# A change to a kernel

A Trainium2 kernel in raw Bass. Each change is traced through the code before it is run; then its result is given, and at the end why.

## The inputs

From the reference program:

~~~python
kernel_name = 'mk_decoder_preln_d1_seqx_r4_d37e57'
~~~

The reference program's inputs, by name, type and shape:

~~~text
x: float32 [4, 1024, 256]
ctx_1024: float32 [4, 77, 256]
L0_attn_time_decay: float32 [64]
L0_attn_time_first: float32 [64]
L0_attn_W_key: float32 [64, 256]
L0_attn_W_value: float32 [64, 256]
L0_attn_W_output: float32 [256, 64]
L0_attn_W_shift: float32 [256, 256]
L0_attn_shift_gate: float32 [256]
L0_attn_ln_w: float32 [256]
L0_attn_ln_b: float32 [256]
L0_xattn_wq: float32 [256, 256]
L0_xattn_bq: float32 [256]
L0_xattn_wk: float32 [256, 256]
L0_xattn_bk: float32 [256]
L0_xattn_wv: float32 [256, 256]
L0_xattn_bv: float32 [256]
L0_xattn_wo: float32 [256, 256]
L0_xattn_bo: float32 [256]
L0_ffn_Wg: float32 [16, 256]
L0_ffn_bg: float32 [16]
L0_ffn_Wgu: float32 [16, 256, 512]
L0_ffn_bgu: float32 [16, 512]
L0_ffn_Wd: float32 [16, 256, 256]
L0_ffn_bd: float32 [16, 256]
~~~

## The kernel

This version passes the check below. Parts that the changes do not touch are left out, as marked.

~~~python
from contextlib import ExitStack
import concourse.bass as bass
from concourse import mybir
ALU = mybir.AluOpType
ACT = mybir.ActivationFunctionType
AX = mybir.AxisListType
F32 = mybir.dt.float32
F16 = mybir.dt.float16
I32 = mybir.dt.int32
U32 = mybir.dt.uint32
ds = bass.ds
P = 128
D = 256
DC = D // P
B, T, KEYS = 4, 1024, 77
NTOK = B * T
TILES = NTOK // P
# ... lines 18 to 23 left out
NCH = -(-GK // P)
LAST = GK - (NCH - 1) * P
GT = 4
GTOK = GT * P
GROUPS = TILES // GT
NEXP, TOPK, E = 16, 2, 256
F = 2 * E
# ... lines 31 to 38 stand in the diff
GUS = XSC * WSC
ONE = 16.0
GDS = 2 * GUS
YS = GDS * WSC
ALPHA, LIMIT = 1.702, 7.0
YCH = 8
YT = TILES // YCH
# ... lines 46 to 63 left out
Q_ALL = Q_CTX + DC * B * KEYS
# ... lines 65 to 68 left out
assert A_PIECES + 2 * PIECES * (NTOK // 512 - 1) == NPIECE
A_ROOTS = 12
assert DC * F == 2 * PW and DC * E == PW
W_DOWN, LOW = 2 * 2 * PW, PW
# ... lines 73 to 79 stand in the diff
        def sb(name, shape, dt):
            return ctx.enter_context(nc.sbuf_tensor(name, shape, dt))
        def sem(name):
            return ctx.enter_context(nc.semaphore(name))
        X = sb("X", [P, TILES, D], F32)
        W16 = sb("W16", [P, NPIECE, 2, PW], F16)
        CST = sb("CST", [P, C_ALL], F32)
        KRAW = sb("KRAW", [P, 2, DC, B, KEYS], F16)
# ... lines 88 to 95 left out
        UP16 = sb("UP16", [P, P], F16)
        ON16 = sb("ON16", [P, P], F16)
        BEX = sb("BEX", [2 * NEXP, F + E], F16)
        TOK = sb("TOK", [P, TILES], I32)
# ... lines 100 to 110 stand in the diff
        def tiles(v):
            return v.rearrange("p (k d) -> p k d", k=16)
        def turned(v):
            return v.rearrange("p (c t) -> p c t", c=DC)
        def halves(v):
            return v.rearrange("p (h c t) -> p h c t", h=2, c=DC)
        TW = ar(8192, GTOK)
        ST = ar(8704, 2 * GTOK).rearrange("p (h t) -> p h t", h=2)
        PB = ar(0, NCH * GTOK).rearrange("p (n t) -> p n t", n=NCH)
        XQ = ar(2560, GT * D).rearrange("p (k d) -> p k d", k=GT)
        XQT = ar(3584, DC * GTOK).rearrange("p (c t) -> p c t", c=DC)
        X3, X3T = XQ, XQT
        QH = ar(4608, DC * GTOK, F16).rearrange("p (b c t) -> p b c t", b=2, c=DC)
# ... lines 124 to 130 stand in the diff
        CU = ar(2052, 2 * E).rearrange("p (b e) -> p b e", b=2)
        CGD = ar(2564, 2 * E).rearrange("p (b e) -> p b e", b=2)
        GH = ar(3076, E, F16).rearrange("p (b c t) -> p b c t", b=2, c=DC)
        GL = ar(3332, E, F16).rearrange("p (b c t) -> p b c t", b=2, c=DC)
        CY = ar(3588, 2 * D).rearrange("p (b e) -> p b e", b=2)
        PAD = ar(7400, ROW)
        OHT = ar(4614, P, F16)[:, 0:P]
        TAB = ar(4742, 2 * P, I32)
        PAIR = ar(5472, 2 * P)
        QUAD = ar(5728, P // 2, I32)
        RUNI = ar(4998, NEXP, I32)
# ... lines 142 to 154 stand in the diff
        VSB = spare(6, 1)[0:KEYS, 0:B * D].rearrange("p (b e) -> p b e", b=B)
        KTMP = spare(6, 1)[:, B * D:B * D + B * KEYS]
        BRAW = spare(7, 1)
        SCR = spare(7, 1)[:, F + E:]
        w2 = w_words[:, 8 * WEX // 2:8 * WEX // 2 + 2 * 16 * D]
        stat = w_words[:, 13 * WEX // 2 + B * D:14 * WEX // 2]
        STAT = stat[:, 0:192].rearrange("p (b k w) -> p b k w", b=2, k=16)
        MVA = stat[:, 192:256].rearrange("p (b k w) -> p b k w", b=2, k=16)
        XN = [tiles(ar(0, 16 * D)), tiles(w2[:, 0:16 * D])]
        XNT = [turned(ar(4096, 16 * D)), turned(w2[:, 16 * D:])]
        XST = [halves(ar(4096, 16 * D)), halves(w2[:, 16 * D:])]
        RS = sb("RS", [P, 2, 2, 16], F32)
        MVQ = sb("MVQ", [P, TILES, 2], F32)
        RSQ = sb("RSQ", [P, 2, TILES], F32)
# ... lines 169 to 173 left out
        MT = sb("MT", [2 * HEADS, GTOK], F16)
        LG = sb("LG", [P, GT, NEXP], F32)
        M8 = sb("M8", [P, GT, 8], F32)
        I8 = sb("I8", [P, GT, 8], U32)
# ... lines 178 to 184 stand in the diff
        def bank(i, n=1):
            return ctx.enter_context(nc.psum_tensor(f"bank{i}", [P, n * 512], F32))
        SC = [bank(0), bank(1)]
        MXP = bank(2, 2)
        NUM, DEN = bank(4), bank(5)
        WA, WB = bank(6), bank(7)
        WK = [WA, WB]
        MXB = MXP[:, :].rearrange("p (b n) -> p b n", b=2)
        TRA, SHA, KVA, OUA = [SC[0], SC[1]], [MXB[:, 0], MXB[:, 1]], [NUM, DEN], [WA, WB]
        LGP, UPP, ONP = MXB[:, 0, 320:384], MXB[:, 0, 384:448], MXB[:, 1, 384:448]
        MTP = [MXB[0:2 * HEADS, h, 320:448].bitcast(F16) for h in range(2)]
        XTP = [SC[0][:, 0:D].bitcast(F16), SC[1][:, 0:D].bitcast(F16)]
        GUP, GTP, YP = [MXB[:, 0], MXB[:, 1]], [NUM, DEN], [WA, WB]
        def cst_w(c0, n, c):
# ... lines 199 to 205 stand in the diff
        names += """a_stat a_aggr a_rs a_nrm a_turn a_ev a_sh a_xg a_xs a_stat2 a_aggr2 a_rs2 a_kv a_tanh a_exp
            a_wkv a_scan a_out a_x1 stq vaq rsq_r root_s""".split()
        names += """xq_r t_mm xqT_r q_mm qh_r ql_r mx_mm mx_r mh_s mh_r mt_mm mT_r sc_mm exp_r pv_mm rec_s at_r
            xb_r out_mm x2_r""".split()
# ... lines 210 to 224 stand in the diff
        ORDER = HALF_TILES[0] + HALF_TILES[1]
        x_t = x.rearrange("(i p) d -> p i d", p=P)
        out_t = out.rearrange("(i p) d -> p i d", p=P)
        def pads(eng, half):
            for e in range(half * NEXP // 2, (half + 1) * NEXP // 2):
                r = eng.value_load(RUNI[0:1, e:e + 1], min_val=0, max_val=XS_ROWS - P)
                eng.dma_start(xs_rows[ds(r, P), :], PAD).then_inc(s[f"pads{half}"], 16)
        @block.sync
        def _(sp):
            def xload(q):
                sp.dma_start(X[:, 8 * q:8 * q + 8, :], x_t[:, 8 * q:8 * q + 8, :]).then_inc(XIN[q], 16)
            xload(0)
            sp.dma_start(CST[:, :], cst).then_inc(s["cst_in"], 16)
# ... lines 238 to 240 left out
            sp.dma_start(KVC[:, 0:Q_ALL], kvc).then_inc(s["kvc_in"], 16)
            sp.dma_start(BRAW[0:2 * NEXP, 0:F + E], bexp).then_inc(s["bex_in"], 16)
            def wload(e, q, h):
                if not (isinstance(h, int) and h == 0):
                    sp.wait_ge(WIN[q], 16 * h)
                sp.dma_start(w_words[:, ds(e * (PIECES * PW), PIECES * PW)].rearrange("p (n w) -> p n w", w=PW),
                             wexp[ds(e * PIECES, PIECES)].rearrange("n p w -> p n w")).then_inc(WIN[q], 16)
# ... lines 248 to 250 left out
            sp.wait_ge(s["v_sb"], B)
            for b in range(B):
                for m in range(DC):
                    sp.dma_start(v_flat[b, m].rearrange("(h k) e -> k h e", k=KEYS),
                                 VSB[:, b, m * P:(m + 1) * P].rearrange("p (h e) -> p h e", h=HG))\
                        .then_inc(s["v_out"], 16)
            sp.wait_ge(s["v_out"], 16 * B * DC)
            def vload(b, first=False):
# ... lines 259 to 265 stand in the diff
            vload(0, True)
            sp.wait_ge(s["a_kv"], 4)
            sp.wait_ge(s["vaq"], 2)
            sp.wait_ge(s["ind_ready"], 1)
            sp.wait_ge(s["bex_ready"], 1)
# ... lines 271 to 280 stand in the diff
            sp.wait_ge(s["pads1"], 16 * (NEXP // 2))
            for q in range(2):
                sp.wait_ge(SCT[q], 16 * TOPK * TILES // 2)
            sp.wait_ge(s["c_cp"], 2)
            def load(n, q, first=False):
# ... lines 286 to 292 stand in the diff
            load(2, 0)
# ... lines 294 to 310 stand in the diff
            n1 = [0]
            def c1(ins):
                n1[0] += 1
                ins.then_inc(s["consts1"], 1)
            def sel(v, op, base, pattern, cm, fill=0.0):
                pool.wait_ge(s["consts1"], n1[0])
                c1(pool.affine_select(out=v, in_=v, compare_op=op, fill=fill, base=base, pattern=pattern,
                                      channel_multiplier=cm))
            c1(pool.memset(HALF[:, :], -0.5))
            c1(pool.memset(ID32[:, :], 0.0))
            sel(ID32[:, :], ALU.not_equal, 0, [[-1, P]], 1, 1.0)
            pool.wait_ge(s["consts1"], n1[0])
            c1(pool.tensor_copy(ID16[:, :], ID32[:, :]))
            assert n1[0] == 4
            def root(mv, rs, k, scale=1.0, alone=False):
                n = rs.shape[2]
                def step(i, ins):
                    ins.then_inc(s["root_s"], 1)
                    w = pool.wait_ge(s["root_s"], k * 3 + i)
                    if alone:
                        w.then_inc(s["pool_past"], 1)
                step(1, pool.tensor_scalar(rs[:, 0], mv[:, :, 1], EPS, 1.0 / (scale * scale), ALU.add, ALU.mult))
                step(2, pool.tensor_tensor(rs[:, 0], rs[:, 0], HALF[:, 0:n], ALU.pow))
                step(3, pool.tensor_tensor(rs[:, 1], rs[:, 0], mv[:, :, 0], ALU.mult))
                return pool.tensor_scalar(rs[:, 1], rs[:, 1], -1.0, 0.0, ALU.mult, ALU.add)
            c1(pool.memset(MK[:, :], 1.0))
            sel(MK[:, :], ALU.is_ge, 0, [[-HD, HG]], 1)
            sel(MK[:, :], ALU.is_ge, HD - 1, [[HD, HG]], -1)
            c1(pool.memset(MV[:, :, :, :, :].rearrange("p a b c d -> p (a b c d)"), 1.0))
# ... lines 340 to 342 left out
                sel(MV[:, :, v], ALU.is_ge, (KEYS - 1) - 2 * KEYS * v, [[-a, n] for a, n in pat], -1)
            c1(pool.memset(ON16[:, :], 1.0))
            c1(pool.memset(UP16[:, :], 1.0))
# ... lines 346 to 352 stand in the diff
            pool.wait_ge(s["consts1"], n1[0])
            c1(pool.tensor_scalar(ECAP[:, :], IOTA[:, :], float(CAP), 0.0, ALU.mult, ALU.add))
            pool.wait_ge(s["consts1"], n1[0])
# ... lines 356 to 374 left out
            def split(n, q):
                pool.wait_ge(s["w_hi"], n + 1).then_inc(s["pool_past"], 1)
                w = W16[:, ds(n, 1), :, :].rearrange("p a v w -> p (a v) w")
                pool.tensor_tensor(w[:, 1], STG[:, q], w[:, 0], ALU.subtract).then_inc(s["w_split"], 1)
            roots_2(1)
            def kcur(b, bp):
                if not (isinstance(b, int) and b < 2):
                    pool.wait_ge(s["sc_mm"], (b - 1) * (4 * NCH))
                for m in range(DC):
                    for v in range(2):
                        ins = pool.tensor_tensor(
                            KCUR[:, ds(bp, 1), m, v].rearrange("p a h k -> p (a h) k"),
                            KRAW[:, v, m, ds(b, 1), :].broadcast_to([P, HG, KEYS]),
# ... lines 388 to 395 left out
            pool.tensor_tensor(IND[:, :], IND[:, :], ind2, ALU.add).then_inc(s["ind_ready"], 1)
# ... lines 397 to 403 left out
            def add_bo(g):
                pool.wait_ge(s["xq_r"], 4 * g + 4)
                for j in range(GT):
                    xt = X[:, ds(g * GT + j, 1), :].rearrange("p a d -> p (a d)")
                    ins = pool.tensor_tensor(xt, xt, CST[:, C_BO:C_BO + D], ALU.add)
                ins.then_inc(s["xb_r"], 1)
            def root3(g):
                pool.wait_ge(s["va3"], g + 1).then_inc(s["pool_past"], 1)
                root(MVA3, RS3, g + A_ROOTS, XSC, True).then_inc(s["rs3_r"], 1)
            def low_rows(g, par):
                pool.wait_ge(s["hi_r"], g + 1)
                for j in range(GT):
                    hl = RB[:, par, j, 0:D].bitcast(F16).rearrange("p (v d) -> p v d", v=2)
                    ins = pool.tensor_tensor(hl[:, 1], X3[:, j, :], hl[:, 0], ALU.subtract)
                ins.then_inc(s["lo_r"], 1)
            def scatter(g, par):
                pool.wait_ge(s["lo_r"], g + 1).then_inc(s["pool_past"], 1)
                pool.wait_ge(s["slot_r"], g + 1).then_inc(s["pool_past"], 1)
                for j in range(GT):
                    for k in range(TOPK):
                        pool.indirect_dma_start(
                            xs_rows, bass.IndirectOffsetOnAxis(ap=SLOT[:, par, k, j:j + 1], axis=0),
                            RB[:, par, j, :], None, bounds_check=XS_ROWS - 1, oob_is_err=True)\
                            .then_inc(SCT[par], 16)
            def body(g, b, par, out=True, log=True, attn=True, nxt=True, nextk=None):
                if attn:
                    add_bo(g)
                if attn and nxt:
                    for k in range(PIECES):
                        split(g * (2 * PIECES) + (A_PIECES + k), k % 2)
                if out:
                    root3(g - 1)
                if log:
                    scatter(g - 2, par)
                if attn and nxt:
                    for k in range(PIECES, 2 * PIECES):
                        split(g * (2 * PIECES) + (A_PIECES + k), k % 2)
                if out:
                    low_rows(g - 1, 1 - par)
# ... lines 443 to 446 left out
            with pool.Fori(1, B - 1) as b:
                body(b * 2, b, 0, nextk=(b + 1) % 2)
                body(b * 2 + 1, b, 1)
            body(GROUPS - 2, B - 1, 0)
            body(GROUPS - 1, B - 1, 1, nxt=False)
# ... lines 452 to 494 stand in the diff
            act.activation(CST[:, C_GATE:C_GATE + D], CST[:, C_GATE:C_GATE + D], ACT.Tanh, scale=0.5)\
                .then_inc(s["gate_tanh"], 1)
            act.activation(SMALL[:, 0:1], CST[:, C_TD:C_TD + 1], ACT.Exp).then_inc(s["etf_exp"], 1)
            act.activation(SMALL[:, 1:2], CST[:, C_TF:C_TF + 1], ACT.Exp).then_inc(s["etf_exp"], 1)
            def whi(n, q, e_sem, loaded):
                act.wait_ge(e_sem, loaded).then_inc(s["act_past"], 1)
                if not (isinstance(n, int) and n < 2):
                    act.wait_ge(s["w_split"], n - 1).then_inc(s["act_past"], 1)
                act.activation(STG[:, q], w_words[:, ds(n * PW, PW)], ACT.Copy, scale=WSC).then_inc(s["w_scaled"], 1)
                act.wait_ge(s["w_scaled"], n + 1).then_inc(s["act_past"], 1)
                act.activation(W16[:, ds(n, 1), 0, :].rearrange("p a w -> p (a w)"), STG[:, q], ACT.Copy)\
                    .then_inc(s["w_hi"], 1)
            def norm_a(p, k, stage, n):
                src = X[:, 16 * p + k, :] if stage == 0 else XN[p][:, k, :]
                act.activation(XN[p][:, k, :], src, ACT.Identity, scale=RS[:, p, 0, n:n + 1],
                               bias=RS[:, p, 1, n:n + 1]).then_inc(s["a_nrm"], 1)
            def evac_a(u, dst):
                act.wait_ge(s["a_turn"], u + 1)
                act.activation(dst, TRA[u % 2][:, 0:D].rearrange("p (c t) -> p c t", c=DC), ACT.Copy)\
# ... lines 514 to 533 left out
            def wkv_exp(w):
# ... lines 535 to 537 left out
                act.activation(TW, KVA[0][:, :], ACT.Tanh, scale=0.5, bias=SMALL[:, 5:6]).then_inc(s["a_tanh"], 1)
                act.wait_ge(s["a_tanh"], w + 1)
                act.activation(TW, TW, ACT.Exp, scale=SMALL[:, 4:5], bias=SMALL[:, 4:5]).then_inc(s["a_exp"], 1)
            stage_1(0)
            stage_1(1)
            for m in range(DC):
                act.wait_ge(s["k_mm"], m + 1)
                act.wait_ge(s["small_ready"], 1)
                act.activation(KRAW[:, 0, m].rearrange("p b k -> p (b k)"), WK[m][:, 0:B * KEYS], ACT.Identity,
                               scale=0.25, bias=SMALL[:, 2 + m:3 + m]).then_inc(s["k_hi"], 1)
# ... lines 548 to 558 left out
            def norm_q(g, j, first=False):
# ... lines 560 to 565 left out
                act.activation(XQ[:, j, :], X[:, ds(g * GT + j, 1), :].rearrange("p a d -> p (a d)"), ACT.Identity,
                               scale=RSQ[:, 0, ds(g * GT + j, 1)], bias=RSQ[:, 1, ds(g * GT + j, 1)])\
                    .then_inc(s["xq_r"], 1)
            def evac_t(g):
                for r in range(2):
                    act.wait_ge(s["t_mm"], 2 * g + r + 1)
                    act.activation(XQT[:, :, 2 * r * P:2 * (r + 1) * P],
                                   WK[r][:, :].rearrange("p (j c t) -> p c j t", j=2, c=DC),
                                   ACT.Copy).then_inc(s["xqT_r"], 1)
# ... lines 575 to 597 left out
            def rows_hi(g, par, k):
                if not (isinstance(k, int) and k == 0):
                    act.wait_ge(SCT[par], k * (16 * TOPK * GT)).then_inc(s["act_past"], 1)
# ... lines 601 to 604 left out
            def evac_t3(g):
                for r in range(2):
                    act.wait_ge(s["t3_mm"], 2 * g + r + 1)
                    act.activation(X3T[:, :, 2 * r * P:2 * (r + 1) * P],
                                   WK[r][:, :].rearrange("p (j c t) -> p c j t", j=2, c=DC),
                                   ACT.Copy).then_inc(s["x3T_r"], 1)
            def pair_exp(g):
                act.wait_ge(s["rd_s"], g + 1)
                act.activation(RD[:, 1, :], RD[:, 0, :], ACT.Exp).then_inc(s["rd_e"], 1)
            def body(g, b, par, out=True, log=True, attn=True, nxt=True):
                first = isinstance(g, int) and g == 0
# ... lines 616 to 630 left out
                if out:
                    norm_3(g - 1)
                    rows_hi(g - 1, 1 - par, b - 1 + par)
                if nxt:
                    evac_q(g + 1, 1 - par)
# ... lines 636 to 655 left out
            with act.Fori(1, B - 1) as b:
                body(b * 2, b, 0)
                body(b * 2 + 1, b, 1)
            body(GROUPS - 2, B - 1, 0)
            body(GROUPS - 1, B - 1, 1, nxt=False)
            body(GROUPS, B, 0, attn=False, nxt=False)
            pair_exp(GROUPS - 1)
            def c_tanh(n, q):
                act.wait_ge(s["cg_r"], n + 1)
                act.activation(CT[:, q], CG[:, q], ACT.Tanh, scale=ALPHA / 2).then_inc(s["ctanh_r"], 1)
            def c_gh(n, q):
# ... lines 667 to 677 stand in the diff
            c_tanh(0, 0)
            c_tanh(1, 1)
            c_gh(0, 0)
            c_tanh(2, 0)
            c_gh(1, 1)
            c_y(0, 0, 0, True)
            c_tanh(3, 1)
            c_gh(2, 0)
            c_y(1, 1, 0, True)
            with act.Fori(0, (NSLOT - 5) // 2) as t:
                c_tanh(t * 2 + 4, 0)
                c_gh(t * 2 + 3, 1)
                c_y(t * 2 + 2, 0, t + 1)
                c_tanh(t * 2 + 5, 1)
                c_gh(t * 2 + 4, 0)
                c_y(t * 2 + 3, 1, t + 1)
            c_tanh(NSLOT - 1, 0)
            c_gh(NSLOT - 2, 1)
            c_y(NSLOT - 3, 0, (NSLOT - 3) // 2)
            c_gh(NSLOT - 1, 0)
            c_y(NSLOT - 2, 1, (NSLOT - 3) // 2)
            c_y(NSLOT - 1, 0, (NSLOT - 1) // 2)
        @block.tensor
        def _(pe):
# ... lines 702 to 784 left out
            pe.wait_ge(s["v_sb"], B)
# ... lines 786 to 803 left out
            def s1_turn(g):
                if isinstance(g, int) and g == 1:
                    pe.wait_ge(s["ql_r"], 2)
                elif not (isinstance(g, int) and g == 0):
                    pe.wait_ge(s["x2_r"], 2 * (g - 1))
# ... lines 809 to 833 left out
            def s2_scores(g, par, bp, m, c, units=iter(())):
# ... lines 835 to 850 left out
                pe.matmul(o, kh, QH[:, par, m], start=False, stop=True).then_inc(s["sc_mm"], 1)
# ... lines 852 to 943 left out
            pe.wait_ge(s["run_s"], 5 * (GROUPS - 1))
# ... lines 945 to 947 left out
            pe.wait_ge(s["run_s"], 5 * GROUPS)
# ... lines 949 to 956 left out
            def c_turn(n, q, t):
                pe.wait_ge(RINS[q], 16 * (t + 1))
# ... lines 959 to 983 left out
            def c_tg(n, q):
                pe.wait_ge(s["cgd_r"], n + 1)
                if not isinstance(n, int) or n >= 2:
                    pe.wait_ge(s["cgl_r"], n - 1)
                for c in range(DC):
                    mm = pe.transpose(GTP[q][:, c * P:(c + 1) * P], CGD[:, q, c * P:(c + 1) * P], ID32[:, :])
                mm.then_inc(s["ctg_mm"], 1)
            def c_down(n, q, e):
                if not isinstance(n, int) or n >= 2:
                    pe.wait_ge(s["cy_r"], n - 1)
                pe.wait_ge(s["cgl_r"], n + 1)
# ... lines 995 to 1001 left out
                mm.then_inc(s["cd_mm"], 1)
# ... lines 1003 to 1036 left out
        def _(dve):
# ... lines 1038 to 1061 left out
            def biases():
# ... lines 1063 to 1065 left out
                dve.tensor_scalar(br[:, F:F + E], br[:, F:F + E], YS / ONE, None, ALU.mult).then_inc(s["bex_s"], 1)
# ... lines 1067 to 1069 left out
                dve.tensor_tensor(br, br, BEX[:, :], ALU.subtract).then_inc(s["bex_s"], 1)
# ... lines 1071 to 1077 left out
                dve.scalar_tensor_tensor(out=BEX[:, :], in0=BEX[:, :], scalar=mhi, in1=br, op0=ALU.mult,
                                         op1=ALU.add).then_inc(s["bex_ready"], 1)
            def vcur(b):
                dve.wait_ge(s["v_in"], (b + 1) * (32 * DC))
                for m in range(DC):
                    for n in range(2):
                        rows, c0, c1 = (P, 0, NCH - 1) if n == 0 else (LAST, NCH - 1, NCH)
                        vf = VFLAT[0:rows, m, c0:c1, :]
                        nn = c1 - c0
                        ins = dve.tensor_tensor(
# ... lines 1088 to 1120 left out
            def recur(p, h):
                w = 2 * p + h
                dve.wait_ge(s["a_exp"], w + 1)
                dve.scalar_tensor_tensor(out=TW, in0=KVA[1][:, :], scalar=SMALL[:, 6:7], in1=TW,
                                         op0=ALU.add, op1=ALU.mult).then_inc(s["a_wkv"], 1)
# ... lines 1126 to 1133 left out
            def add_1(p, h):
                for r in range(4):
# ... lines 1136 to 1139 left out
                    dve.tensor_tensor(xt, xt, OUA[r % 2][:, :], ALU.add).then_inc(s["a_x1"], 1)
# ... lines 1141 to 1161 left out
            dve.tensor_scalar(gate, gate, -0.5, 0.5, ALU.mult, ALU.add).then_inc(s["wsh_done"], 1)
# ... lines 1163 to 1180 left out
            def s1_ql(g, par):
                for m in range(DC):
                    dve.wait_ge(s["qh_r"], 2 * g + m + 1)
                    dve.scalar_tensor_tensor(out=QL[:, par, m], in0=WK[m][:, :], scalar=CST[:, C_BQ + m:C_BQ + m + 1],
                                             in1=QH[:, par, m], op0=ALU.add, op1=ALU.subtract).then_inc(s["ql_r"], 1)
            def s1_max(g):
                for u in range(16):
                    j, m, half = u // 4, u // 2 % 2, u % 2
                    dve.wait_ge(s["mx_mm"], 16 * g + (u + 1))
                    dve.tensor_reduce(MX[:, j, m * HG + 4 * half:m * HG + 4 * half + 4],
                                      MXB[:, half, 0:GK // 2].rearrange("p (h k) -> p h k", k=KEYS),
                                      AX.X, ALU.max).then_inc(s["mx_r"], 1)
# ... lines 1193 to 1199 left out
            def s2_attn(g, m):
                dve.wait_ge(s["pv_mm"], 2 * g + (m + 1))
                dve.reciprocal(AT[:, m], DEN[:, :]).then_inc(s["rec_s"], 1)
                dve.wait_ge(s["rec_s"], 2 * g + (m + 1))
                dve.tensor_tensor(AT[:, m], AT[:, m], NUM[:, :], ALU.mult).then_inc(s["at_r"], 1)
            def s2_x2(g):
                for r in range(2):
# ... lines 1207 to 1209 left out
                    xt = X[:, ds(g * GT + 2 * r, 2), :].rearrange("p a d -> p (a d)")
                    dve.tensor_tensor(xt, xt, WK[r][:, :], ALU.add).then_inc(s["x2_r"], 1)
            def s3_stats(g):
                dve.wait_ge(s["x2_r"], 2 * g + 2).then_inc(s["dve_past"], 1)
                for j in range(GT):
                    ins = dve.bn_stats(STAT3[:, j, :], X[:, ds(g * GT + j, 1), :].rearrange("p a d -> p (a d)"))
                ins.then_inc(s["st3"], 1)
                dve.wait_ge(s["st3"], g + 1).then_inc(s["dve_past"], 1)
                if not (isinstance(g, int) and g == 0):
# ... lines 1219 to 1222 left out
            def s3_logits(g, par, k):
                dve.wait_ge(s["lg_mm"], g + 1)
                dve.scalar_tensor_tensor(
                    out=LG[:, :, :], in0=LGP.rearrange("p (j e) -> p j e", j=GT), scalar=1.0 / XSC,
                    in1=CST[:, C_BG:C_BG + NEXP].unsqueeze(1).broadcast_to([P, GT, NEXP]),
                    op0=ALU.mult, op1=ALU.add).then_inc(s["lg_r"], 1)
# ... lines 1229 to 1233 left out
                dve.tensor_tensor(RD[:, 0, :], M8[:, :, 1], M8[:, :, 0], ALU.subtract).then_inc(s["rd_s"], 1)
# ... lines 1235 to 1238 left out
                dve.tensor_copy(IF[:, :, :], I8[:, :, 0:TOPK]).then_inc(s["if_r"], 1)
                dve.wait_ge(s["if_r"], g + 1)
                for q in range(TOPK):
                    ins = dve.tensor_tensor(MS[:, q], IOTA[:, :].unsqueeze(1).broadcast_to([P, GT, NEXP]),
                                            IF[:, :, q:q + 1].broadcast_to([P, GT, NEXP]), ALU.is_equal)
                ins.then_inc(s["ms_s"], 1)
                dve.wait_ge(s["ms_s"], g + 1)
# ... lines 1246 to 1260 stand in the diff
                        .then_inc(s["run_s"], 1)
                    dve.wait_ge(s["run_s"], 5 * g + (j + 1))
                dve.tensor_tensor(LG[:, :, :], RUN[:, 0:GT, :], UPP.rearrange("p (j e) -> p j e", j=GT),
                                  ALU.add).then_inc(s["run_s"], 1)
                dve.wait_ge(s["run_s"], 5 * g + 5)
                dve.tensor_copy(RUN[:, 0, :], RUN[:, GT, :]).then_inc(s["pos_s"], 1)
                for q in range(TOPK):
                    ins = dve.tensor_tensor(MS[:, q], MS[:, q], LG[:, :, :], ALU.mult)
                ins.then_inc(s["sl_s"], 1)
                dve.wait_ge(s["sl_s"], g + 1)
                dve.tensor_reduce(SLF[:, :, :], MS[:, :, :, :], AX.X, ALU.add).then_inc(s["slf_s"], 1)
                dve.wait_ge(s["slf_s"], g + 1)
                dve.tensor_copy(SLOT[:, par], SLF[:, :, :]).then_inc(s["slot_r"], 1)
            def body(g, b, par, b1=None, out=True, log=True, attn=True, nxt=True):
                if log:
                    s3_logits(g - 2, par, b - 1)
# ... lines 1277 to 1279 left out
                if log:
                    s3_slots(g - 2, par)
                if attn:
                    s2_attn(g, 0)
                if nxt:
                    s1_ql(g + 1, 1 - par)
# ... lines 1286 to 1298 left out
            with dve.Fori(1, B - 1) as b:
# ... lines 1300 to 1306 left out
            dve.wait_ge(s["lo_r"], GROUPS)
            dve.wait_ge(s["pos_s"], GROUPS)
# ... lines 1309 to 1330 left out
            link(dve.tensor_scalar(j_in, j_in, float(P), None, ALU.mult))
            row = CW[:, 0, 1:2]
            link(dve.scalar_tensor_tensor(out=row, in0=ei, scalar=float(CAP), in1=j_in, op0=ALU.mult, op1=ALU.add))
            link(dve.tensor_scalar(row, row, float(NEXP * CAP), None, ALU.min))
            link(dve.tensor_scalar(CW[:, 0, 0:1], ei, float(NEXP - 1), None, ALU.min))
            link(dve.tensor_scalar(DIAG, ID16[:, :], CW[:, 0, 0:1], None, ALU.mult))
            for v in range(2):
                link(dve.tensor_scalar(CW[:, 8 + v], IOTA[:, :], CW[:, 0, 0:1], ONE, ALU.is_equal, ALU.mult))
            dve.wait_ge(s["c_mm"], 3)
            dve.tensor_copy(EXB, NUM[:, 0:P]).then_inc(s["eb_r"], 1)
# ... lines 1341 to 1344 left out
            dve.scalar_tensor_tensor(out=PAIR[0:1, P:P + P // 2], in0=odd[:, :, 1], scalar=float(NEXP),
                                     in1=odd[:, :, 0], op0=ALU.mult, op1=ALU.add)
            dve.scalar_tensor_tensor(out=PAIR[0:1, P + P // 2:2 * P - 1], in0=odd[:, 1:, 0], scalar=float(NEXP),
                                     in1=odd[:, 0:P // 2 - 1, 1], op0=ALU.mult, op1=ALU.add)\
                .then_inc(s["quad_s"], 1)
            dve.wait_ge(s["quad_s"], 2)
            dve.scalar_tensor_tensor(out=QUAD[0:1, 0:P // 2 - 2], in0=PAIR[0:1, P + P // 2 + 1:2 * P - 1],
                                     scalar=float(NEXP ** 2), in1=PAIR[0:1, P:P + P // 2 - 2],
                                     op0=ALU.mult, op1=ALU.add).then_inc(s["c_cp"], 1)
# ... lines 1354 to 1364 left out
            def c_glu(n, q):
                dve.wait_ge(s["ctanh_r"], n + 1)
                dve.scalar_tensor_tensor(out=CT[:, q], in0=CT[:, q], scalar=1.0, in1=CG[:, q],
                                         op0=ALU.add, op1=ALU.mult).then_inc(s["ct1_r"], 1)
                dve.wait_ge(s["ct1_r"], n + 1)
# ... lines 1370 to 1381 stand in the diff
            c_gate(1, 1)
            c_gl(0, 0)
            c_glu(1, 1)
            with dve.Fori(0, (NSLOT - 3) // 2) as t:
                c_xt(t * 2 + 3, 1)
# ... lines 1387 to 1409 stand in the diff
    from concourse.bass_utils import run_bass_kernel_spmd
    a = {k: np.asarray(v) for k, v in inputs.items()}
    def chunks(w):
# ... lines 1413 to 1428 left out
    ctx_t = a["ctx_1024"].reshape(B * KEYS, D).T
# ... lines 1430 to 1439 left out
    arrays = {"x": a["x"].reshape(NTOK, D), "cst": cst, "kvc": kvc, "wexp": wexp, "bexp": bexp}
    arrays = {f"in_{n}": np.ascontiguousarray(v) for n, v in arrays.items()}
    nc = bacc.Bacc("TRN2", target_bir_lowering=False, num_devices=1)
    args = [nc.dram_tensor(n, v.shape, mybir.dt.from_np(v.dtype), kind="ExternalInput").ap()
            for n, v in arrays.items()]
    args.append(nc.dram_tensor("out_0", (NTOK, D), F32, kind="ExternalOutput").ap())
    build_decoder(nc, *args)
    r = run_bass_kernel_spmd(nc, [arrays], core_ids=[0])
    return np.asarray(r.results[0]["out_0"]).reshape(B, T, D)
~~~

## The check

Each version is built for the chip and then run in the instruction-level simulator with its race detector on. The run must end, and the outputs must be finite and agree with the reference within bounds. A version can fail by a data race, a semaphore race, a deadlock, NaN or inf, wrong values, a read of memory that it has not written, or a refusal by the build. The simulator fills memory that was never written with NaN and refuses most reads of bytes that still belong to an earlier tile.

## Change 1, to the kernel above

~~~diff
--- before.py
+++ after.py
@@ -31,8 +31,7 @@
 CAP = NTOK + P
 NSLOT = (TOPK * NTOK + NEXP * (P - 1)) // P
 XS_ROWS = NEXP * CAP + P
-ROW = D + 2
-FAR = 1 << 20
+ROW = D + 4
 EPS = 1e-5
 XSC = 16.0
 WSC = 16.0
@@ -73,7 +72,7 @@
 WEX = 2 * PIECES * PW
 def build_decoder(nc, x, cst, kvc, wexp, bexp, out):
     xs_rows = nc.dram_tensor("xs_rows", (XS_ROWS, ROW), F32, kind="Internal").ap()
-    y_rows = nc.dram_tensor("y_rows", (TOPK * NTOK, D), F32, kind="Internal").ap()
+    sums = nc.dram_tensor("sums", (NTOK + P, D), F32, kind="Internal").ap()
     v_flat = nc.dram_tensor("v_flat", (B, HEADS // HG, GK, HD), F32, kind="Internal").ap()
     ctx = ExitStack()
     with ctx:
@@ -100,11 +99,11 @@
         IOTA = sb("IOTA", [P, NEXP], F32)
         RUN = sb("RUN", [P, GT + 1, NEXP], F32)
         ECAP = sb("ECAP", [P, NEXP], F32)
-        RW = sb("RW", [P, TOPK, TILES], F32)
+        RW = sb("RW", [P, GT], F32)
         HALF = sb("HALF", [P, TPB], F32)
         SMALL = sb("SMALL", [P, 16], F32)
         STG = sb("STG", [P, 2, PW], F32)
-        AR = sb("AR", [P, 9744], F32)
+        AR = sb("AR", [P, 9760], F32)
         def ar(at, n, dt=F32):
             v = AR[:, at:at + n]
             return v if dt == F32 else v.bitcast(dt)
@@ -124,7 +123,7 @@
         QL = ar(5632, DC * GTOK, F16).rearrange("p (b c t) -> p b c t", b=2, c=DC)
         AT = ar(6656, DC * GTOK).rearrange("p (c t) -> p c t", c=DC)
         RB = ar(7680, 2 * GT * ROW).rearrange("p (b k w) -> p b k w", b=2, k=GT)
-        RIN = ar(0, 2 * ROW).rearrange("p (b w) -> p b w", b=2)
+        RIN = ar(7680, 2 * ROW).rearrange("p (b w) -> p b w", b=2)
         XTS = ar(516, 2 * D, F16).rearrange("p (b v t) -> p b v t", b=2, v=4)
         CG = ar(1028, 2 * E).rearrange("p (b e) -> p b e", b=2)
         CT = ar(1540, 2 * E).rearrange("p (b e) -> p b e", b=2)
@@ -142,13 +141,11 @@
         CW = ar(5014, 10 * NEXP).rearrange("p (a e) -> p a e", e=NEXP)
         CWI = ar(5014 + 10 * NEXP, NEXP, I32)
         NIX = ar(5190, 2, I32)
-        IXF = ar(5192, 2)
-        CIX = ar(5194, NSLOT)
+        WY = ar(5192, 4).rearrange("p (a q) -> p a q", a=2)
         DIAG = ar(5273, P // 2, F16)
         EXB = ar(5337, P)
         w_flat = W16[:, :, :, :].rearrange("p n v w -> p (n v w)")
         w_words = w_flat.bitcast(F32)
-        Y01 = w_words[:, 0:TOPK * TILES * D].rearrange("p (k i d) -> p k i d", k=TOPK, i=TILES)
         def spare(e, n):
             return w_words[:, e * WEX // 2:(e + n) * WEX // 2]
         KVC = spare(NEXP - 2, 2)
@@ -178,7 +175,6 @@
         IF = sb("IF", [P, GT, TOPK], F32)
         MS = sb("MS", [P, TOPK, GT, NEXP], F32)
         MS16 = sb("MS16", [P, GT, NEXP], F16)
-        TOKF = sb("TOKF", [P, TILES], F32)
         SLF = sb("SLF", [P, TOPK, GT], F32)
         SLOT = sb("SLOT", [P, 2, TOPK, GT], I32)
         RD = sb("RD", [P, 3, GT], F32)
@@ -199,7 +195,7 @@
             return CST[:, c0 + c * n:c0 + (c + 1) * n]
         names = []
         names += """cst_in kvc_in bex_in xin0 xin1 xin2 xin3 w_in0 w_in1 v_out v_in sct0 sct1 pads0 pads1 rin0 rin1
-            ysc0 ysc1 y_in0 y_in1 y_in2 y_in3 y_in4 y_in5 y_in6 y_in7 out_done""".split()
+            ysum x2_out out_done""".split()
         names += """consts1 consts_ready ind_ready small_ready gate_tanh etf_exp wsh_ready wsh_done wkv_ready
             kv_bias_ready k_mm k_hi k_tmp k_ready kcur_r v_mm v_sb vcur_r bex_s bex_ready w_scaled w_hi
             w_split""".split()
@@ -210,15 +206,13 @@
         names += """st3 va3 rs3_r xn3_r hi_r lo_r t3_mm x3T_r lg_mm lg_r top_r ix_r if_r ms_s ms_r px_mm rd_s rd_e
             rd_r run_s pos_s sl_s slf_s slot_r""".split()
         names += """c_tab c_tabe c_mm quad_s c_cp eb_r pad_r ct_mm cxt_r cgu_mm cg_r cu_r ctanh_r ct1_r cgd_r
-            ctg_mm cgh_r cgl_r cd_mm cy_r ixa ixb cix_r nix_r f_s f_r""".split()
+            ctg_mm cgh_r cgl_r cd_mm cy_r wy_s wy_r nix_r""".split()
         names += """act_past pool_past dve_past""".split()
         s = {n: sem(n) for n in names}
         SCT = [s["sct0"], s["sct1"]]
         RINS = [s["rin0"], s["rin1"]]
-        YSC = [s["ysc0"], s["ysc1"]]
         XIN = [s[f"xin{i}"] for i in range(4)]
         WIN = [s["w_in0"], s["w_in1"]]
-        YIN = [s[f"y_in{i}"] for i in range(YCH)]
         block = ctx.enter_context(nc.Block())
         HALF_TILES = [[bb * TPB + SHIFT_TILES * h + j for bb in range(2) for j in range(SHIFT_TILES)]
                       for h in range(2)]
@@ -259,7 +253,7 @@
                 if not first:
                     sp.wait_ge(s["vcur_r"], b)
                 for m in range(DC):
-                    v = v_flat[ds(b, 1), m].rearrange("a n e -> (a n) e")
+                    v = v_flat[b, m]
                     sp.dma_start(VFLAT[:, m, 0:NCH - 1, :],
                                  v[0:(NCH - 1) * P, :].rearrange("(n p) e -> p n e", p=P)).then_inc(s["v_in"], 16)
                     sp.dma_start(VFLAT[0:LAST, m, NCH - 1, :], v[(NCH - 1) * P:GK, :]).then_inc(s["v_in"], 16)
@@ -271,10 +265,21 @@
             with sp.Fori(3, NEXP // 2) as h:
                 wload(h * 2, 0, h)
                 wload(h * 2 + 1, 1, h)
-            with sp.Fori(1, B) as b:
-                vload(b)
+            sums_t = sums[0:NTOK, :].rearrange("(i p) d -> p i d", p=P)
+            def x2_out(g):
+                sp.wait_ge(s["x2_r"], 2 * g + 2)
+                sp.dma_start(sums_t[:, GT * g:GT * (g + 1), :], X[:, GT * g:GT * (g + 1), :]).then_inc(s["x2_out"], 16)
+            vload(1)
+            x2_out(0)
+            vload(2)
+            x2_out(1)
+            x2_out(2)
+            vload(3)
+            for g in range(3, GROUPS):
+                x2_out(g)
             sp.wait_ge(s["c_tab"], 1)
             sp.wait_ge(s["pad_r"], 2)
+            sp.dma_start(sums[NTOK:NTOK + P, :], PAD[:, 0:D]).then_inc(s["x2_out"], 16)
             pads(sp, 0)
             sp.dma_start(xs_rows[NEXP * CAP:XS_ROWS, :], PAD).then_inc(s["pads0"], 16)
             sp.wait_ge(s["pads0"], 16 * (NEXP // 2 + 1))
@@ -286,7 +291,8 @@
                 r = sp.value_load(TAB[0:1, ds(P + n, 1)], min_val=0, max_val=XS_ROWS - P)
                 if not first:
                     sp.wait_ge(s["ct_mm"], n - 1)
-                    sp.wait_ge(s["cix_r"], n - 1)
+                    sp.wait_ge(s["nix_r"], n - 1)
+                    sp.wait_ge(s["wy_r"], n - 1)
                 sp.dma_start(RIN[:, q, :], xs_rows[ds(r, P), :]).then_inc(RINS[q], 16)
             load(0, 0, True)
             load(1, 1, True)
@@ -294,17 +300,11 @@
             with sp.Fori(0, (NSLOT - 3) // 2) as t:
                 load(t * 2 + 3, 1)
                 load(t * 2 + 4, 0)
-            for q in range(2):
-                sp.wait_ge(YSC[q], 16 * ((NSLOT + 1 - q) // 2))
-            y_t = y_rows.rearrange("(k i p) d -> p k i d", k=TOPK, p=P)
+            sp.wait_ge(s["ysum"], 16 * NSLOT)
+            sums_c = sums[0:NTOK, :].rearrange("(c p i) d -> c p (i d)", c=YCH, p=P)
+            out_c = out.rearrange("(c p i) d -> c p (i d)", c=YCH, p=P)
             for c in range(YCH):
-                for k in range(TOPK):
-                    sp.dma_start(Y01[:, k, YT * c:YT * (c + 1), :], y_t[:, k, YT * c:YT * (c + 1), :])\
-                        .then_inc(YIN[c], 16)
-            for c in range(YCH):
-                sp.wait_ge(s["f_r"], YT * (c + 1))
-                sp.dma_start(out_t[:, YT * c:YT * (c + 1), :], X[:, YT * c:YT * (c + 1), :])\
-                    .then_inc(s["out_done"], 16)
+                sp.dma_start(out_c[c], sums_c[c]).then_inc(s["out_done"], 16)
             sp.wait_ge(s["out_done"], 16 * YCH)
         @block.gpsimd
         def _(pool):
@@ -346,7 +346,6 @@
             sel(UP16[:, :], ALU.is_gt, 0, [[1, P]], -1)
             c1(pool.iota(TOK[:, :], [[P, TILES]], base=0, channel_multiplier=1))
             pool.wait_ge(s["consts1"], n1[0])
-            c1(pool.tensor_scalar(TOKF[:, :], TOK[:, :], 1.0, float(NTOK), ALU.mult, ALU.add))
             c1(pool.iota(SCR[:, 700:700 + NEXP].bitcast(I32), [[1, NEXP]], base=0, channel_multiplier=0))
             pool.wait_ge(s["consts1"], n1[0])
             c1(pool.tensor_copy(IOTA[:, :], SCR[:, 700:700 + NEXP].bitcast(I32)))
@@ -452,43 +451,25 @@
             body(GROUPS, B, 0, attn=False)
             pool.memset(PAD, 0.0).then_inc(s["pad_r"], 1)
             pool.wait_ge(s["pad_r"], 1)
-            pool.memset(PAD[:, D:D + 1], float(FAR)).then_inc(s["pad_r"], 1)
+            pool.tensor_scalar(PAD[:, D:D + 1].bitcast(I32), TOK[:, 0:1], 1.0, float(NTOK), ALU.mult, ALU.add)\
+                .then_inc(s["pad_r"], 1)
             scatter(GROUPS - 1, 1)
             pool.wait_ge(s["eb_r"], 1)
-            def y_index(n, q, t):
+            pool.wait_ge(s["x2_out"], 16 * (GROUPS + 1))
+            def y_add(n, q, t):
                 pool.wait_ge(RINS[q], 16 * (t + 1)).then_inc(s["pool_past"], 1)
-                pool.tensor_tensor(IXF[:, q:q + 1], RIN[:, q, D + 1:ROW], EXB[:, ds(n, 1)], ALU.subtract)\
-                    .then_inc(s["ixa"], 1)
-                pool.wait_ge(s["ixa"], n + 1).then_inc(s["pool_past"], 1)
-                pool.tensor_scalar(IXF[:, q:q + 1], IXF[:, q:q + 1], 0.0, float(NTOK), ALU.is_equal, ALU.mult)\
-                    .then_inc(s["ixb"], 1)
-                pool.wait_ge(s["ixb"], n + 1).then_inc(s["pool_past"], 1)
-                pool.tensor_tensor(CIX[:, ds(n, 1)], RIN[:, q, D:D + 1], IXF[:, q:q + 1], ALU.subtract)\
-                    .then_inc(s["cix_r"], 1)
-            def y_scatter(n, q, t, first=False):
-                if not first:
-                    pool.wait_ge(YSC[q], 16 * t).then_inc(s["pool_past"], 1)
-                pool.wait_ge(s["cix_r"], n + 1).then_inc(s["pool_past"], 1)
-                pool.tensor_copy(NIX[:, q:q + 1], CIX[:, ds(n, 1)]).then_inc(s["nix_r"], 1)
+                pool.tensor_copy(NIX[:, q:q + 1], RIN[:, q, D:D + 1].bitcast(I32)).then_inc(s["nix_r"], 1)
                 pool.wait_ge(s["cy_r"], n + 1).then_inc(s["pool_past"], 1)
                 pool.wait_ge(s["nix_r"], n + 1).then_inc(s["pool_past"], 1)
+                if not (isinstance(n, int) and n == 0):
+                    pool.wait_ge(s["ysum"], 16 * n).then_inc(s["pool_past"], 1)
                 pool.indirect_dma_start(
-                    y_rows, bass.IndirectOffsetOnAxis(ap=NIX[:, q:q + 1], axis=0), CY[:, q, :], None,
-                    bounds_check=TOPK * NTOK - 1, oob_is_err=False).then_inc(YSC[q], 16)
-            y_index(0, 0, 0)
-            y_index(1, 1, 0)
-            y_index(2, 0, 1)
-            y_index(3, 1, 1)
-            y_scatter(0, 0, 0, True)
-            y_index(4, 0, 2)
-            y_scatter(1, 1, 0, True)
-            with pool.Fori(1, (NSLOT - 3) // 2) as t:
-                y_index(t * 2 + 3, 1, t + 1)
-                y_scatter(t * 2, 0, t)
-                y_index(t * 2 + 4, 0, t + 2)
-                y_scatter(t * 2 + 1, 1, t)
-            for n in range(NSLOT - 3, NSLOT):
-                y_scatter(n, n % 2, n // 2)
+                    sums, bass.IndirectOffsetOnAxis(ap=NIX[:, q:q + 1], axis=0), CY[:, q, :], None,
+                    bounds_check=NTOK + P - 1, oob_is_err=True, compute_op=ALU.add).then_inc(s["ysum"], 16)
+            y_add(0, 0, 0)
+            with pool.Fori(0, (NSLOT - 1) // 2) as t:
+                y_add(t * 2 + 1, 1, t)
+                y_add(t * 2 + 2, 0, t + 1)
         @block.scalar
         def _(act):
             act.wait_ge(s["cst_in"], 16)
@@ -667,11 +648,12 @@
                 act.wait_ge(s["ctg_mm"], n + 1)
                 act.activation(GH[:, q].rearrange("p c t -> p (c t)"), GTP[q][:, 0:E], ACT.Copy)\
                     .then_inc(s["cgh_r"], 1)
-            def c_y(n, q, t, first=False):
+            def c_y(n, q, t=0, first=False):
                 act.wait_ge(s["cd_mm"], n + 1)
+                act.wait_ge(s["wy_r"], n + 1)
                 if not first:
-                    act.wait_ge(YSC[q], 16 * t)
-                act.activation(CY[:, q], YP[q][:, 0:D], ACT.Copy, scale=1.0 / YS).then_inc(s["cy_r"], 1)
+                    act.wait_ge(s["ysum"], 16 * (n - 1))
+                act.activation(CY[:, q], YP[q][:, 0:D], ACT.Copy, scale=WY[:, 1, q:q + 1]).then_inc(s["cy_r"], 1)
             act.wait_ge(s["c_tab"], 1)
             act.wait_ge(s["pad_r"], 2)
             pads(act, 1)
@@ -1246,15 +1228,17 @@
                 dve.tensor_tensor(MS16[:, :, :], MS[:, 0], MS[:, 1], ALU.add).then_inc(s["ms_r"], 1)
                 if not (isinstance(k, int) and k == 0):
                     dve.wait_ge(SCT[par], k * (16 * TOPK * GT))
-                dve.tensor_copy(RB[:, par, :, D], TOKF[:, ds(g * GT, GT)])
+                dve.tensor_copy(RB[:, par, :, D].bitcast(I32), TOK[:, ds(g * GT, GT)])
                 dve.tensor_copy(RB[:, par, :, D + 1], IF[:, :, 0])
             def s3_slots(g, par):
                 dve.wait_ge(s["rd_e"], g + 1)
                 dve.tensor_scalar(RD[:, 2, :], RD[:, 1, :], 1.0, None, ALU.add).then_inc(s["rd_r"], 1)
-                dve.wait_ge(s["rd_r"], 2 * g + 1)
-                dve.reciprocal(RW[:, 0, ds(g * GT, GT)], RD[:, 2, :]).then_inc(s["rd_r"], 1)
-                dve.wait_ge(s["rd_r"], 2 * g + 2)
-                dve.tensor_tensor(RW[:, 1, ds(g * GT, GT)], RD[:, 1, :], RW[:, 0, ds(g * GT, GT)], ALU.mult)
+                dve.wait_ge(s["rd_r"], 3 * g + 1)
+                dve.reciprocal(RW[:, :], RD[:, 2, :]).then_inc(s["rd_r"], 1)
+                dve.wait_ge(s["rd_r"], 3 * g + 2)
+                dve.tensor_tensor(RB[:, par, :, D + 2], RD[:, 1, :], RW[:, :], ALU.mult).then_inc(s["rd_r"], 1)
+                dve.wait_ge(s["rd_r"], 3 * g + 3)
+                dve.tensor_tensor(RB[:, par, :, D + 3], RW[:, :], RB[:, par, :, D + 2], ALU.subtract)
                 dve.wait_ge(s["px_mm"], g + 1)
                 for j in range(GT):
                     dve.tensor_tensor(RUN[:, j + 1, :], RUN[:, j, :], ONP[:, j * NEXP:(j + 1) * NEXP], ALU.add)\
@@ -1370,12 +1354,25 @@
                 dve.wait_ge(s["cu_r"], n + 1)
                 dve.scalar_tensor_tensor(out=CGD[:, q], in0=CU[:, q], scalar=GUS, in1=CT[:, q],
                                          op0=ALU.add, op1=ALU.mult).then_inc(s["cgd_r"], 1)
+            def c_weight(n, q, t):
+                dve.wait_ge(RINS[q], 16 * (t + 1))
+                if not isinstance(n, int) or n >= 2:
+                    dve.wait_ge(s["cy_r"], n - 1)
+                dve.scalar_tensor_tensor(out=WY[:, 0, q:q + 1], in0=RIN[:, q, D + 1:D + 2], scalar=EXB[:, ds(n, 1)],
+                                         in1=RIN[:, q, D + 3:D + 4], op0=ALU.is_equal, op1=ALU.mult)\
+                    .then_inc(s["wy_s"], 1)
+                dve.wait_ge(s["wy_s"], n + 1)
+                dve.tensor_scalar(WY[:, 1, q:q + 1], WY[:, 0, q:q + 1], RIN[:, q, D + 2:D + 3], 1.0 / YS,
+                                  ALU.add, ALU.mult).then_inc(s["wy_r"], 1)
             def c_gl(n, q):
                 dve.wait_ge(s["cgh_r"], n + 1)
                 dve.tensor_tensor(GL[:, q].rearrange("p c t -> p (c t)"), GTP[q][:, 0:E],
                                   GH[:, q].rearrange("p c t -> p (c t)"), ALU.subtract).then_inc(s["cgl_r"], 1)
+            dve.wait_ge(s["eb_r"], 1)
             c_xt(0, 0)
+            c_weight(0, 0, 0)
             c_xt(1, 1)
+            c_weight(1, 1, 0)
             c_gate(0, 0)
             c_glu(0, 0)
             c_xt(2, 0)
@@ -1387,23 +1384,17 @@
                 c_gate(t * 2 + 2, 0)
                 c_gl(t * 2 + 1, 1)
                 c_glu(t * 2 + 2, 0)
+                c_weight(t * 2 + 2, 0, t + 1)
                 c_xt(t * 2 + 4, 0)
                 c_gate(t * 2 + 3, 1)
                 c_gl(t * 2 + 2, 0)
                 c_glu(t * 2 + 3, 1)
+                c_weight(t * 2 + 3, 1, t + 1)
             c_gate(NSLOT - 1, 0)
             c_gl(NSLOT - 2, 1)
             c_glu(NSLOT - 1, 0)
+            c_weight(NSLOT - 1, 0, (NSLOT - 1) // 2)
             c_gl(NSLOT - 1, 0)
-            for c in range(YCH):
-                dve.wait_ge(YIN[c], 32)
-                for i in range(YT * c, YT * (c + 1)):
-                    dve.scalar_tensor_tensor(out=X[:, i, :], in0=Y01[:, 0, i, :], scalar=RW[:, 0, i:i + 1],
-                                             in1=X[:, i, :], op0=ALU.mult, op1=ALU.add).then_inc(s["f_s"], 1)
-                for i in range(YT * c, YT * (c + 1)):
-                    dve.wait_ge(s["f_s"], i + 1)
-                    dve.scalar_tensor_tensor(out=X[:, i, :], in0=Y01[:, 1, i, :], scalar=RW[:, 1, i:i + 1],
-                                             in1=X[:, i, :], op0=ALU.mult, op1=ALU.add).then_inc(s["f_r"], 1)
 def kernel(**inputs):
     import numpy as np
     import concourse.bacc as bacc
~~~

### Trace

1. Hunks in order.
 - ROW goes from 258 to 260, and FAR is removed.
 - `sums` of (NTOK+P, D) in DRAM replaces `y_rows`.
 - RW shrinks to [P, GT]; AR grows from 9744 to 9760 words.
 - RIN moves from word 0 to 7680.
 - IXF, CIX, Y01 and TOKF go, and WY (4 words at 5192) arrives.
 - Semaphores ysc*, y_in*, ixa, ixb, cix_r, f_s and f_r go; ysum, x2_out, wy_s and wy_r arrive.
 - SP: `vload` indexing is static, `x2_out` stores are added, `load` waits on nix_r and wy_r, and the tail copies `sums` to `out`.
 - Pool: `y_index` and `y_scatter` become one `y_add`, an accumulating scatter.
 - ACT: `c_y` takes its scale from WY and waits on wy_r and ysum.
 - DVE: token and weight columns go into RB, `c_weight` is added, and the final combine is removed.

2. Space and overlaps. RB is 2*4*260 = 2080 words at 7680, ending at 9760, which equals the new AR. PAD is 7400 to 7660, below RB. RIN is 520 words, 7680 to 8200, inside RB. Does a load overwrite rows still being scattered? SP first waits `SCT[q], 16 * TOPK * TILES // 2` = 512. Each parity has 4 groups of 8 scatters at 16, which is 512. That closes it. WY at 5192..5196 lies where IXF and CIX were, below DIAG at 5273.

3. Seeding `sums`. `x2_out(g)` waits x2_r >= 2g+2, the two adds of the group, before it reads X. Pool waits `s["x2_out"], 16 * (GROUPS + 1)` = 144: eight stores plus the PAD store. All must be complete for the full count, so the first accumulate cannot meet them. The order `vload(1)`, `x2_out(0)`, `vload(2)`, `x2_out(1)`, `x2_out(2)`, `vload(3)` asks for group 2's output before batch 3's load. Batch 3 serves groups 6 and 7, so no cycle appears in the printed lines.

4. Row contents. RB column D holds TOK as int32, D+1 the first expert, D+2 the second weight w1, and D+3 w0-w1. rd_r now counts three per group, and the waits are 3g+1, 3g+2, 3g+3, which agree. In `c_weight`, (expert match)*(w0-w1)+w1 gives w0 or w1, then 1/YS. The values are right. Pad rows hold 4096+p, within `bounds_check=NTOK + P - 1`, and are distinct across partitions. Within one slot every row names a different destination, so the warning in the Trainium skill's DMA page about repeated accumulate indices does not bite.

5. Accumulates against each other. `y_add(n)` waits ysum >= 16n before issuing, so at most one is in flight. NIX[q] is rewritten at n after `y_add(n-1)` waited 16(n-1), which covers scatter n-2. `c_y(n)` waits 16(n-1), so CY[q] is free. These are sound as orders; whether they can all be met is the next question.

6. Counts. NSLOT = (8192 + 2032)//128 = 79. The Pool loop makes 39 trips: t=0 gives slots 1 and 2, t=20 gives 41 and 42, t=38 gives 77 and 78. RINS thresholds are 16(t+1) on bank 1 and 16(t+2) on bank 0, which match.

7. Run-ahead of the loads. `load(n)` waits nix_r >= n-1. The nix_r increment of slot n-2 sits at the top of `y_add(n-2)`, behind the whole of `y_add(n-3)` on the Pool queue. Before the change the wait was on cix_r, and Pool ran `y_index` 0 to 3 before the first `y_scatter`, so loads 2 to 5 did not need any CY. Now load(2) needs nix_r >= 1, met by `y_add(0)`'s copy once slot 0 is loaded. load(3) needs nix_r >= 2, the copy of `y_add(1)`. That stands behind `pool.wait_ge(s["cy_r"], n + 1)` with n=0, so load(3) needs cy_r >= 1, which is `c_y(0)`.

8. What does `c_y(0)` stand behind? ACT's order is `c_tanh(0, 0)`, `c_tanh(1, 1)`, `c_gh(0, 0)`, `c_tanh(2, 0)`, `c_gh(1, 1)`, `c_y(0, 0, 0, True)`. `c_tanh(2)` begins with `act.wait_ge(s["cg_r"], n + 1)`, so cg_r must reach 3. The Trainium skill's PSUM page states ScalarE's queue is strict FIFO, so `c_y(0)` cannot pass it.

9. Who brings cg_r to 3? The body of `c_gate` is left out, but CG is the buffer the tanh reads, and the DVE stage named `c_gate` comes directly before `c_glu`, which waits the tanh and reads CG. cg_r of slot 2 is thus `c_gate(2)`. DVE's order: `c_xt(0)`, weight 0, `c_xt(1)`, weight 1, `c_gate(0)`, `c_glu(0)`, `c_xt(2)`, `c_gate(1)`, `c_gl(0)`, `c_glu(1)`, and then the loop, whose first instruction group at t=0 is `c_xt(t*2 + 3, 1)` = `c_xt(3)`. `c_gate(2)` comes after it.

10. What does `c_xt(3)` need? It evacuates the transposed rows of slot 3, made by PE's `c_turn`, which opens with `pe.wait_ge(RINS[q], 16 * (t + 1))`: q=1, t=1, so RINS[1] >= 32. Only load(3) brings that. Its body is left out too, yet a copy of a transpose result has to follow that transpose.

11. Closing the ring at the first trip: load(3) waits nix_r 2; Pool is at `y_add(0)` waiting cy_r 1; ACT is at `c_tanh(2)` waiting cg_r 3; DVE is at `c_xt(3)`, waiting for the transpose; PE waits for RINS[1] at 32; SP is at load(3). Could wy_r or ysum loosen it? wy_r is 2 by then, enough for load(3), and ysum is not yet asked for. No engine has another instruction that could move the ring. No timing choice enters.

12. Remaining places. `c_weight(2)` after `c_glu(2)` is before load(4)'s need of wy_r 3 only for slot 2, and `c_xt(4)` follows it, so that wait is orderly. The tail's DRAM-to-DRAM copies wait ysum = 16*79, all adds. WY rewrites wait cy_r n-1, so the old scale has been read.

13. Weighing. The values, space and races examined hold. The merged `y_add` ties the index copy of slot 1 to the finished output of slot 0, while ACT and DVE are pipelined to need slot 3 loaded before slot 0's output. The ring is met on every schedule, at load(3), before any result leaves. The forecast is a hang; the reserve is for the left-out bodies of `c_gate` and `c_xt`.

Verdict before the run: it deadlocks (chance of passing: 5 in 100).

### Result

The version deadlocked.

~~~text
DeadlockException: Deadlock detected!
simulate(): machine quiescent with 8 timeline(s) still parked — deadlock:
  Core 0: PE waits for SP, SP waits for PL, PL waits for ACT, ACT waits for DVE, DVE waits for PE.
  The program has branches, so an instruction said to be still to come may never run.
  Core 0: PE is stuck at I-4803 (EventSemaphore, just before kernel.py:945): rin1 (Sem116) is 16 and must be >= 32. SP I-356 (DMACopy, kernel.py:296) would add 16, but comes 2 instructions after I-351, where SP is stuck.
  Core 0: SP is stuck at I-351 (EventSemaphore, just before kernel.py:296): nix_r (Sem232) is 1 and must be >= 2. PL I-1308 (TensorCopy, kernel.py:461) would add 1, but comes 8 instructions after I-1293, where PL is stuck; 1 more instruction would add to it.
  Core 0: PL is stuck at I-1293 (EventSemaphore, just before kernel.py:466): cy_r (Sem229) is 0 and must be >= 1. ACT I-2708 (Activation, kernel.py:656) would add 1, but comes 3 instructions after I-2703, where ACT is stuck; 6 more instructions would add to it.
  Core 0: ACT is stuck at I-2703 (Activation, kernel.py:646): cg_r (Sem220) is 2 and must be >= 3. DVE I-7051 (TensorScalarPtr, kernel.py:1345) would add 1, but comes 2 instructions after I-7047, where DVE is stuck; 2 more instructions would add to it.
  Core 0: DVE is stuck at I-7047 (TensorCopy, kernel.py:1342): ct_mm (Sem217) is 3 and must be >= 4. PE I-4807 (Matmult, kernel.py:945) would add 1, but comes 4 instructions after I-4803, where PE is stuck; 5 more in
~~~

## Trying a fix

Step 11 found this ring. The message matches: `rin1` 16 of 32, `nix_r` 1 of 2, `cy_r` 0 of 1, `cg_r` 2 of 3, `ct_mm` 3 of 4. Slot n+1's index copy must precede slot n's `cy_r` wait, once accumulate n-1 has released that `NIX` column.

~~~diff
--- before.py
+++ after.py
@@ -457,18 +457,24 @@
             pool.wait_ge(s["eb_r"], 1)
             pool.wait_ge(s["x2_out"], 16 * (GROUPS + 1))
-            def y_add(n, q, t):
+            def y_index(n, q, t):
                 pool.wait_ge(RINS[q], 16 * (t + 1)).then_inc(s["pool_past"], 1)
                 pool.tensor_copy(NIX[:, q:q + 1], RIN[:, q, D:D + 1].bitcast(I32)).then_inc(s["nix_r"], 1)
-                pool.wait_ge(s["cy_r"], n + 1).then_inc(s["pool_past"], 1)
+            def y_add(n, q, t, last=False):
                 pool.wait_ge(s["nix_r"], n + 1).then_inc(s["pool_past"], 1)
                 if not (isinstance(n, int) and n == 0):
                     pool.wait_ge(s["ysum"], 16 * n).then_inc(s["pool_past"], 1)
+                if not last:
+                    y_index(n + 1, 1 - q, t + q)
+                pool.wait_ge(s["cy_r"], n + 1).then_inc(s["pool_past"], 1)
                 pool.indirect_dma_start(
                     sums, bass.IndirectOffsetOnAxis(ap=NIX[:, q:q + 1], axis=0), CY[:, q, :], None,
                     bounds_check=NTOK + P - 1, oob_is_err=True, compute_op=ALU.add).then_inc(s["ysum"], 16)
+            y_index(0, 0, 0)
             y_add(0, 0, 0)
-            with pool.Fori(0, (NSLOT - 1) // 2) as t:
+            with pool.Fori(0, (NSLOT - 3) // 2) as t:
                 y_add(t * 2 + 1, 1, t)
                 y_add(t * 2 + 2, 0, t + 1)
+            y_add(NSLOT - 2, 1, (NSLOT - 3) // 2)
+            y_add(NSLOT - 1, 0, (NSLOT - 1) // 2, True)
         @block.scalar
         def _(act):
~~~

Slot 1's index copy now precedes the wait for `c_y(0)`, so load(3) can go, and slot n+1's copy likewise releases load(n+3). Two `NIX` columns suffice, because `ysum` at 16n shows accumulate n-1 finished. The copies still number 79 and the last slot asks for none. The risk is a second ring through `c_weight(2)`, which waits for `c_y(0)` while load(4) waits for it; it appears if the left-out TensorE order puts slot 4's turn before slot 0's `c_down`, which is unlikely. Chance of passing: 77 in 100.

The patched version passed the check.

The run confirms that one slot of lead in the index copies cures the ring within the checked schedule; the patched version was not run on a chip. The accumulating scatter and its sequence stay. With two `NIX` columns, the copy for slot n+1 waits for accumulate n-1, so the lead is capped there. The forecast guessed at the left-out TensorE order around `c_weight(2)`; the pass shows no second ring, and so that slot 4's turn does not stand before slot 0's `c_down`, for that order would close one; the rest of the order stays unseen. No further place needs mending.

## Why change 1 failed

A wait holds whatever follows it in its engine's program, so a circle of such waits ends the run on every schedule.

Before the change, `y_index` ran for slots 0 to 3 ahead of the first `y_scatter`, and `CIX` had a column per slot, so the first four index steps stood behind no output; `y_index(4)` was the first to stand behind one, that of slot 0.

A chip would be harmed too: the Trainium skill's page on debugging hangs names unsatisfiable semaphore waits as a cause of hangs (not run).

The trace in hindsight. The decisive work is steps 7 to 11, which name every link of the ring. Steps 9 and 10 inferred the left-out bodies of `c_gate` and `c_xt`; the stuck waits bear the inference out.

Step 12 calls `c_weight(2)` orderly without testing its own wait for `cy_r` at 1, which stands before `c_xt(4)`; the PE order that decides it is left out. The patched version keeps that wait and passed, so it is met. The values and accumulates cleared in steps 4 and 5 lay past or beside the stop, and the first result did not settle them; the pass of the patched version, which leaves nearly all of those lines alone, supports them within the check.

To carry over. When a change merges an early buffer-freeing step with a late consuming step on one in-order engine, recount how many slots the loads can run ahead, and compare that with the lookahead that the other engines' program orders require.
